# A change to a kernel

A Trainium2 kernel in raw Bass. Each change is traced through the code before it is run; then its result is given, and at the end why.

## The inputs

The reference program's inputs, by name, type and shape:

~~~text
x: float32 [16, 112, 256]
cond_1024: float32 [16, 256]
ctx_1024: float32 [16, 375, 256]
L0_xcond_attn1_wq: float32 [256, 1024]
L0_xcond_attn1_wk: float32 [256, 1024]
L0_xcond_attn1_wv: float32 [256, 1024]
L0_xcond_attn1_wo: float32 [1024, 256]
L0_xcond_attn1_bo: float32 [256]
L0_xcond_attn2_wq: float32 [256, 1024]
L0_xcond_attn2_wk: float32 [256, 1024]
L0_xcond_attn2_wv: float32 [256, 1024]
L0_xcond_attn2_wo: float32 [1024, 256]
L0_xcond_attn2_bo: float32 [256]
L0_xcond_ff_w1: float32 [256, 2048]
L0_xcond_ff_b1: float32 [2048]
L0_xcond_ff_w2: float32 [1024, 256]
L0_xcond_ff_b2: float32 [256]
L0_xcond_norm1_w: float32 [256, 512]
L0_xcond_norm1_b: float32 [512]
L0_xcond_norm2_w: float32 [256, 512]
L0_xcond_norm2_b: float32 [512]
L0_xcond_norm3_w: float32 [256, 512]
L0_xcond_norm3_b: float32 [512]
L0_ffn_router_w: float32 [256, 64]
L0_ffn_shared_gate_w: float32 [256, 128]
L0_ffn_shared_up_w: float32 [256, 128]
L0_ffn_shared_down_w: float32 [128, 256]
L0_ffn_expert_gate_k: float32 [64, 256, 128]
L0_ffn_expert_up_k: float32 [64, 256, 128]
L0_ffn_expert_down_k: float32 [64, 128, 256]
L1_xcond_ln1_w: float32 [256]
L1_xcond_ln1_b: float32 [256]
L1_xcond_ln2_w: float32 [256]
L1_xcond_ln2_b: float32 [256]
L1_xcond_Wq: float32 [1024, 256]
L1_xcond_Wkv: float32 [2048, 256]
L1_xcond_Wo: float32 [256, 1024]
L1_ffn_W1: float32 [8, 256, 1024]
L1_ffn_b1: float32 [8, 1024]
L1_ffn_W2: float32 [8, 1024, 256]
L1_ffn_b2: float32 [8, 256]
L1_ffn_Wr: float32 [256, 8]
L1_ffn_br: float32 [8]
~~~

## The kernel

This version passes the check below. Parts that the changes do not touch are left out, as marked.

~~~python
from contextlib import ExitStack
import concourse.bass as bass
from concourse import mybir
F32 = mybir.dt.float32
I32 = mybir.dt.int32
ALU = mybir.AluOpType
ACT = mybir.ActivationFunctionType
AXX = mybir.AxisListType.X
PE, DVE = mybir.EngineType.PE, mybir.EngineType.DVE
B, T, D = 16, 112, 256
S = 375
H, DH = 16, 64
INNER = H * DH
P = 128
# ... lines 15 to 61 left out
    def __init__(self, turn, i, unroll=4):
        self.turn = unroll // 4 * turn + i // 4
# ... lines 64 to 66 left out
def build(nc, a, out, stop=None):
    with ExitStack() as ctx:
# ... lines 69 to 76 left out
        ident = sb("ident", [P, P])
# ... lines 78 to 118 left out
        before = sb("before", [P, P])
# ... lines 120 to 188 left out
        psG = ps("psG", [P, 4, 512])
        psT = ps("psT", [P, 2, 512])
        psO = ps("psO", [P, 2, 512])
# ... lines 192 to 226 left out
        def inverse_root(engine, chain, y, var, t, v):
            chain(engine.tensor_scalar(v, var, EPS, None, ALU.add))
            chain(engine.tensor_scalar(y.bitcast(I32), v.bitcast(I32), -0.5, RSQRT_SEED, ALU.mult, ALU.add))
            for _ in range(3):
# ... lines 231 to 234 left out
        def inverse_root_column(engine, note, chain, y, var, t, v, eps=EPS, gain=64.0):
# ... lines 236 to 247 left out
        class Signals:
            def __init__(self, n, ring):
# ... lines 250 to 284 left out
                    self.idT_full = sem("idT_full")
# ... lines 286 to 305 left out
                self.xg_in = [sem(f"xg_in{n}_{i}") for i in range(4)]
                self.ring_in = [sem(f"ring_in{n}_{i}") for i in range(ring)]
                self.y_stored = [sem(f"y_stored{n}_{i}") for i in range(4)]
# ... lines 309 to 312 left out
        def scores1(u):
            return psG[0:T, 1 + 2 * u, 0:4 * T] if u < 2 else psT[0:T, u - 2, 0:4 * T]
        def turned1(u):
            return psG[0:T, 1 + 2 * u, 0:4 * T] if u < 2 else psT[0:T, u - 2, 0:4 * T]
# ... lines 317 to 322 left out
        def pair_bank(order, slot, i):
            return psT[:, i, :] if slot == 2 else psG[:, order[slot][i], :]
# ... lines 325 to 342 left out
        def _(sp):
# ... lines 344 to 473 left out
        def _(pool):
            nc.gpsimd.memset(ident[:], 0.0).then_inc(consts, 1)
            pool.wait_ge(consts, 1)
            nc.gpsimd.affine_select(out=ident[:], in_=ident[:], compare_op=ALU.not_equal, fill=1.0, base=0,
# ... lines 478 to 702 left out
            def batchL(b, turned, routed):
# ... lines 704 to 707 left out
                if routed:
                    scatter1(b - 3, routed > 1)
# ... lines 710 to 729 left out
        def _(pe):
# ... lines 731 to 733 left out
            def bank_for_act():
# ... lines 735 to 737 left out
                return psG[:, act.turn, :]
            def bank_for_dve():
# ... lines 740 to 742 left out
                return psG[:, 2 + dve.turn, :]
# ... lines 744 to 752 left out
            def only_act():
                n = act.next()
                pe.wait_ge(act_evac, n - 1)
                return psG[:, 0, :]
            def only_dve():
                n = dve.next()
                pe.wait_ge(dve_evac, n - 1)
                return psG[:, 2, :]
            def spread_half(spread, g, bank):
                pe.wait_ge(rinv_ready, sums.next())
                for p in range(4):
                    mm = nc.tensor.transpose(bank[:, p * T:(p + 1) * T],
                                             spread[:, 8 * g + 2 * p:8 * g + 2 * p + 2, :].rearrange("t h d -> t (h d)"),
                                             ident[0:T, 0:T])
# ... lines 767 to 775 left out
            def self_turn(u):
                pe.wait_ge(rinv_ready, sums.next())
                for j in range(4):
                    mm = nc.tensor.transpose(turned1(u)[:, j * T:(j + 1) * T], probs[:, u, j * T:(j + 1) * T],
                                             ident[0:T, 0:T])
                mm.then_inc(probsT_ready, 1)
            def self_outputs(g):
                pe.wait_ge(copied_dve, cd.now() + g + 1)
                pe.wait_ge(copied_act, ca.now() + g + 1)
                for j in range(4):
                    for i in range(2):
                        h = 8 * g + 2 * j + i
                        mm = nc.tensor.matmul(psO[DH * i:DH * i + DH, g, j * T:(j + 1) * T], v1[0:T, 0, h * DH:(h + 1) * DH],
                                              probsT[0:T, g, i, j * T:(j + 1) * T], start=True, stop=True)
                mm.then_inc(outputs_ready, 1)
            def attention(order, qT, kT, v, keys, size, spread, banks={}, fill=None, late=None):
# ... lines 792 to 806 left out
                                         stop=True).then_inc(scores_ready, 1)
                def turn(u):
                    if u == 0 and "T" in banks:
                        pe.wait_ge(*banks["T"])
                    for i in range(2):
                        pe.wait_ge(probs_ready, u0 + 2 * u + i + 1)
                        for c, (k0, kn) in enumerate(ch):
                            ke = kn + kn % 2
                            mm = nc.tensor.transpose(pair_bank(order, turned_slot(u), i)[0:ke, c * T:(c + 1) * T],
                                                     probs[:, 2 * (u % 2) + i, k0:k0 + ke], ident[0:T, 0:T])
                        mm.then_inc(probsT_ready, 1)
                def outputs(u):
                    pe.wait_ge(copied_dve, d0 + u + 1)
                    pe.wait_ge(copied_act, a0 + u + 1)
                    if u in free_for_outputs:
                        pe.wait_ge(*free_for_outputs[u])
                    for c, (k0, kn) in enumerate(ch):
                        for i in range(2):
                            h = 2 * u + i
                            mm = nc.tensor.matmul(psO[DH * i:DH * i + DH, u // 4, (u % 4) * T:(u % 4 + 1) * T],
                                                  v[0:kn, c, h * DH:(h + 1) * DH],
                                                  probsT[0:kn, u % 2, i, c * T:(c + 1) * T],
                                                  start=(c == 0), stop=(c == len(ch) - 1))
                    if u % 4 == 3:
                        mm.then_inc(outputs_ready, 1)
                for k in range(0, PAIRS, 2):
                    scores(k)
                    scores(k + 1)
                    if k == 0 and late:
                        free_for_scores, free_for_outputs = late()
                    if k:
                        outputs(k - 2)
                        outputs(k - 1)
                    turn(k)
                    turn(k + 1)
                if fill:
                    fill(0)
                outputs(PAIRS - 2)
                outputs(PAIRS - 1)
                for g in range(2):
                    spread_half(spread, g, psT[:, g, :])
                if fill:
                    fill(1)
                unit.next(H)
                ca.next(PAIRS)
                cd.next(PAIRS)
                scaled.next(2)
            def project_T(wt, hT, n0, nchunks, bank):
                for j in range(nchunks):
                    for c in range(DC):
                        mm = nc.tensor.matmul(bank[:, j * T:(j + 1) * T], wt[:, c, n0 + j * P:n0 + (j + 1) * P],
                                              hT[:, c, :], start=(c == 0), stop=(c == DC - 1))
                return mm
            def keys_T(wt, n0, j, src, n, bank):
                for c in range(DC):
                    mm = nc.tensor.matmul(bank[:, 0:n], wt[:, c, n0 + j * P:n0 + (j + 1) * P], src[:, c, 0:n],
                                          start=(c == 0), stop=(c == DC - 1))
                return mm
            def values(wt, n0, src, k0, kn, half, bank):
                for c in range(DC):
                    mm = nc.tensor.matmul(bank[0:kn, 0:512], src[:, c, k0:k0 + kn],
                                          wt[:, c, n0 + half * 512:n0 + (half + 1) * 512],
                                          start=(c == 0), stop=(c == DC - 1))
                return mm
            def project_out(wo, oT_, n, turned=True, plain=False):
                bank = bank_for_dve()
                for c in range(n):
                    if plain and c == 0:
                        pe.wait_ge(scale_ready, scaled.next())
                    elif turned and c % 4 == 0:
                        pe.wait_ge(oT_ready, outs.next())
                    mm = nc.tensor.matmul(bank[0:T, 0:D], oT_[:, c, :], wo[:, c, :], start=(c == 0), stop=(c == n - 1))
                mm.then_inc(dve_full, 1)
# ... lines 880 to 885 stand in the diff
                    mm = nc.tensor.transpose(bank[:, c * T:(c + 1) * T], hn[:, c * P:(c + 1) * P], ident[0:T, 0:T])
                mm.then_inc(act_full, 1)
            def half_qk(w, name, side):
                if first:
                    pe.wait_ge(w_in[name], 16)
                if side == 0:
                    project_T(w, hT1, 0, 4, bank_for_act()).then_inc(act_full, 1)
                else:
                    project_T(w, hT1, 512, 4, bank_for_dve()).then_inc(dve_full, 1)
            def keys2(j, alone=False):
                if j % 2 == 0:
                    keys_T(wk2, 0, j, ctxT, S, only_act() if alone else bank_for_act()).then_inc(act_full, 1)
                else:
                    keys_T(wk2, 0, j, ctxT, S, only_dve() if alone else bank_for_dve()).then_inc(dve_full, 1)
            def values2(c, alone=False, sides=(0, 1)):
                if 0 in sides:
                    values(wv2, 0, ctxT, c * SC, SC, 0, only_act() if alone else bank_for_act()).then_inc(act_full, 1)
                if 1 in sides:
                    values(wv2, 0, ctxT, c * SC, SC, 1, only_dve() if alone else bank_for_dve()).then_inc(dve_full, 1)
            def val1():
                if first:
                    pe.wait_ge(w_in["v1"], 16)
                values(wv1, 0, hT1, 0, T, 0, bank_for_act()).then_inc(act_full, 1)
                values(wv1, 0, hT1, 0, T, 1, bank_for_dve()).then_inc(dve_full, 1)
            nw = wview(16384, 6, 512)
            def affine_terms(bank, n0, n1):
                for n in range(n0, n1):
                    for j in range(4):
                        for c in range(DC):
                            at = (4 * (n - n0) + j) * B
                            mm = nc.tensor.matmul(bank[:, at:at + B], nw[:, 2 * n + c, j * P:(j + 1) * P], condT[:, c, :],
                                                  start=(c == 0), stop=(c == DC - 1))
                return mm
            pe.wait_ge(consts, 2)
            pe.wait_ge(first_in, 48)
            pe.wait_ge(w_in["nw"], 16)
            affine_terms(bank_for_dve(), 0, 1).then_inc(dve_full, 1)
            affine_terms(psO[:, 0, :], 1, 3).then_inc(aff_full, 1)
            first = True
            pe.wait_ge(stats_done, 1)
            transpose_h(hn1)
            pe.wait_ge(act_evac, act.now())
            for side in range(2):
                half_qk(wq1, "q1", side)
            for side in range(2):
                half_qk(wk1, "k1", side)
            val1()
            first = False
            pe.wait_ge(ctx_in, 16)
            pe.wait_ge(w_in["k2"], 16)
            for j in range(4):
                keys2(j)
            def tile_T(r):
                pe.wait_ge(S0.normed, r + 1)
                for c in range(DC):
                    mm = nc.tensor.transpose(psT[:, 0, c * T:(c + 1) * T], hrow[:, c * P:(c + 1) * P], ident[0:T, 0:T])
                mm.then_inc(S0.route_a, 1)
            def tile_logits(r):
                pe.wait_ge(S0.hT_ready, r + 1)
                for c in range(DC):
                    mm = nc.tensor.matmul(psT[0:T, 1, 0:64], hTt[:, c, :], rw0[:, c, :], start=(c == 0), stop=(c == DC - 1))
                mm.then_inc(S0.logits_full, 1)
            def tile_ranks(r):
                pe.wait_ge(S0.mask_ok, r + 1)
                nc.tensor.matmul(psT[0:T, 0, 0:64], ones[0:T, 0:T], cumr[:], start=True, stop=False)
                nc.tensor.matmul(psT[0:T, 0, 0:64], before[0:T, 0:T], mskr[:], start=False,
                                 stop=True).then_inc(S0.ranks_full, 1)
            def self_attention():
                before_a, before_d = act.now(), dve.now()
                keys2(4, True)
                pe.wait_ge(act_evac, before_a)
                pe.wait_ge(dve_evac, before_d)
                self_scores(0)
# ... lines 959 to 974 left out
            def late_queries():
                dve.next()
                project_T(wq2, hT2, 512, 4, psO[:, 1, :]).then_inc(dve_full, 1)
                return {PAIRS // 2: (dve_evac, dve.now())}
            def next_keys():
                pe.wait_ge(act_evac, act.now())
                dve.next()
                project_T(wk1, hT1, 0, 4, psO[:, 0, :]).then_inc(dve_full, 1)
                return {0: (dve_evac, dve.now())}
            def batch(b, begin, last):
# ... lines 985 to 1032 left out
                if last:
                    keep_busy(psO[:, 0, :], 5)
# ... lines 1035 to 1047 left out
                if last:
                    keep_busy(psO[:, 0, :], 1)
# ... lines 1050 to 1068 left out
            def shared_up(g, k):
                for c in range(DC):
                    n = GT if g < 3 else GT - T
                    mm = nc.tensor.matmul(psG[:, 2 * (g % 2) + k, 0:n], shw[:, 256 * c + P * k:256 * c + P * (k + 1)],
                                          hTall[:, c, GT * g:GT * g + n], start=(c == 0), stop=(c == DC - 1))
                if g == 3:
                    for c in range(DC):
                        mm = nc.tensor.matmul(psG[:, 2 * (g % 2) + k, GT - T:GT],
                                              shw[:, 256 * c + P * k:256 * c + P * (k + 1)], hTt[:, c, :],
                                              start=(c == 0), stop=(c == DC - 1))
                mm.then_inc(S0.sh_gu, 1)
            def shared_down(g):
                pe.wait_ge(S0.sh_h, g + 1)
                if g:
                    pe.wait_ge(S0.sh_done, 2 * g)
                for i in range(4):
                    mm = nc.tensor.matmul(psO[0:T, i // 2, D * (i % 2):D * (i % 2) + D], hS[:, g, T * i:T * (i + 1)],
                                          shw[:, 512:768], start=True, stop=True)
                    if i % 2:
                        mm.then_inc(S0.sh_y, 1)
            pe.wait_ge(sh_in, 16)
            pe.wait_ge(S0.sh_rows, 16)
            pe.wait_ge(act_evac, act.now())
            shared_up(0, 0)
            shared_up(0, 1)
            pe.wait_ge(dve_evac, dve.now())
            shared_up(1, 0)
            tile_T(B - 1)
            tile_logits(B - 1)
            shared_up(1, 1)
            tile_ranks(B - 1)
            shared_down(0)
            shared_up(2, 0)
            shared_up(2, 1)
            def tables0():
                s, E, NB_ = S0, L0E.E, L0E.NP
                pe.wait_ge(s.slots_ok, B)
                nc.tensor.matmul(psT[0:E, 1, 100:101], cumr[:], ones[0:T, 0:1], start=True, stop=True).then_inc(s.counts_full, 1)
                pe.wait_ge(s.blocks_ok, 1)
                nc.tensor.matmul(psT[:, 1, 128:128 + E], bmat[0:E, :], before[0:E, 0:E], start=True, stop=True)
                nc.tensor.matmul(psT[0:E, 1, 192:194], upto[0:E, 0:E], ecol[0:E, 1:3], start=True,
                                 stop=True).then_inc(s.incl_full, 1)
                pe.wait_ge(s.incl_ok, 1)
                nc.tensor.matmul(psT[0:1, 0, 64:64 + NB_], ecol[0:E, 2:3], gmat[0:E, 0:NB_], start=True, stop=True)
                nc.tensor.matmul(psT[0:1, 0, 352:352 + E], ones[0:E, 0:1], gmat[0:E, NB_:NB_ + E], start=True, stop=True)
                nc.tensor.matmul(psT[0:1, 0, 416:416 + E], ecol[0:E, 1:2], gmat[0:E, NB_ + E:NB_ + 2 * E], start=True,
                                 stop=True)
                for i, n in enumerate((P, L0E.NBLK - P)):
                    for k in range(2):
                        at = 2 * P * i + k
                        mm = nc.tensor.matmul(psT[0:n, 0, 496 + 4 * i + k:497 + 4 * i + k], gmat[0:E, at:at + 2 * n - 1:2],
                                              ecol[0:E, 6:7], start=True, stop=True)
                mm.then_inc(s.rows_full, 1)
            def shared():
                s = S0
                pe.wait_ge(s.sh_h, 2)
                shared_up(3, 0)
                shared_up(3, 1)
                shared_down(1)
                shared_down(2)
                keep_busy(psG[:, 0, :], 4)
                pe.wait_ge(s.idrow_ok, 1)
                nc.tensor.transpose(psT[:, 0, 368:496], idrowf0[:, 0, :], ident[:]).then_inc(s.idT_full, 1)
                shared_down(3)
                pe.wait_ge(s.idrow_ok, 2)
                nc.tensor.transpose(psT[:, 1, 208:208 + L0E.NBLK - P], idrowf0[0:L0E.NBLK - P, 1, :],
                                    ident[0:L0E.NBLK - P, 0:L0E.NBLK - P]).then_inc(s.idT_full, 1)
            def tile_T1(r):
                pe.wait_ge(S1.normed, r + 1)
                for c in range(DC):
                    mm = nc.tensor.transpose(psT[:, 0, c * T:(c + 1) * T], hrow[:, c * P:(c + 1) * P], ident[0:T, 0:T])
                mm.then_inc(S1.route_a, 1)
            def tile_logits1(r):
                pe.wait_ge(S1.hT_ready, r + 1)
                for c in range(DC):
                    mm = nc.tensor.matmul(psT[0:T, 1, 0:L1E.E], hTt[:, c, :], rw1[:, c, :], start=(c == 0), stop=(c == DC - 1))
                mm.then_inc(S1.logits_full, 1)
            def tile_ranks1(r):
                pe.wait_ge(S1.mask_ok, r + 1)
                nc.tensor.matmul(psT[0:T, 0, 0:L1E.E], ones[0:T, 0:T], cum1, start=True, stop=False)
                nc.tensor.matmul(psT[0:T, 0, 0:L1E.E], before[0:T, 0:T], msk1, start=False,
# ... lines 1150 to 1161 stand in the diff
                nc.tensor.matmul(psT[0:1, 0, 416:416 + E], ecol[0:E, 1:2], gmat[0:E, NB_ + E:NB_ + 2 * E], start=True,
# ... lines 1163 to 1168 stand in the diff
            loaded_rank = pe.alloc_register("loaded_rank")
            def load_rank(j, i, l):
                pe.reg_load(loaded_rank, brow[0:1, bass.ds(j, 1)])
                pe.reg_alu(ranks[i], loaded_rank, 0, ALU.max)
            def rank_at(i, l):
                return pe.snap(ranks[i], min_val=0, max_val=l.E - 1)
            def blocks0(l, s):
                pe.wait_ge(s.tables, 1)
                pe.wait_ge(s.sh_done, B // 2)
                pe.wait_ge(s.ids_in, 1)
                pe.sem_inc(s.y_full, 1)
                half = l.piece
                slots = [pe.alloc_register(f"ring_slot{i}") for i in range(UNROLL)]
                def weights(c, i, k):
                    if k:
                        return lower[i % UNROLL][:, 256 * c:256 * c + 256]
                    slot = pe.snap(slots[i % UNROLL], min_val=0, max_val=(l.R - 1) * l.wsize)
                    return W[:, bass.ds(RING + slot + 256 * c, 256)]
                def load_upper(j, i):
                    pe.reg_load((slots[i % UNROLL], slots[(i + 1) % UNROLL]), urow[0:1, bass.ds(j, 2)])
                def pair(turn, i, lo, hi=0):
                    if hi < 1:
                        if lo >= 1:
                            pe.wait_ge(s.xT_done, At(turn, i, UNROLL).j)
                        for k in range(i, i + 2):
                            j = At(turn, k, UNROLL)
                            pe.wait_ge(s.xg_in[j.m], 16 * (j.turn + 1))
                            for c in range(DC):
                                mm = nc.tensor.transpose(psG[:, j.m2, c * P:(c + 1) * P], xg0[:, j.m, c * P:(c + 1) * P],
                                                         ident[:])
                            mm.then_inc(s.xT_full, 1)
                            if lo == 0 or (lo == 1 and k == i):
                                keep_busy(psG[:, 3, 256:512], 2)
                        load_upper(At(turn, i, UNROLL).j, i)
                    if lo >= 2:
                        for k in range(i - 4, i - 2):
                            j = At(turn, k, UNROLL)
                            pe.wait_ge(s.h_done, j.j + 1)
                            nc.tensor.transpose(psT[:, j.m2, 0:P], hh[:, j.m2, :], ident[:]).then_inc(s.hT_full, 1)
                    if lo >= 1 and hi < 2:
                        for k in range(i - 2, i):
                            j = At(turn, k, UNROLL)
                            pe.wait_ge(s.xT_done, j.j + 1)
                            pe.wait_ge(s.up_copied, j.j + 1)
                            for c in range(DC):
                                for h in range(2):
                                    mm = nc.tensor.matmul(psG[half * h:half * h + half, 2 + j.m2, 0:256],
                                                          xT0[:, j.m, c, half * h:half * h + half], weights(c, k, h),
                                                          start=(c == 0), stop=(c == DC - 1))
                            mm.then_inc(s.gu_full, 1)
                    if lo >= 2:
                        for k in range(i - 4, i - 2):
                            j = At(turn, k, UNROLL)
                            pe.wait_ge(s.hT_done, j.j + 1)
                            pe.wait_ge(s.down_copied, j.j + 1)
                            if not (isinstance(j.j, int) and j.j < 2):
                                pe.wait_ge(s.y_done, j.j - 1)
                            for h in range(2):
                                mm = nc.tensor.matmul(psO[half * h:half * h + half, j.m2, 0:D],
                                                      hhT[:, j.m2, half * h:half * h + half], weights(2, k, h),
                                                      start=True, stop=True)
                            mm.then_inc(s.y_full, 1)
                for i in range(0, UNROLL, 2):
                    pair(0, i, i // 2)
                with pe.Fori(1, l.NBLK // UNROLL) as turn:
                    for i in range(0, UNROLL, 2):
                        pair(turn, i, 2)
                for i in range(0, 4, 2):
                    pair(l.NBLK // UNROLL, i, 2, i // 2 + 1)
            def blocks1(l, s):
                pe.wait_ge(s.tables, 1)
                pe.sem_inc(s.y_full, 1)
                def step(turn, i, lo, hi=0):
                    j = At(turn, i)
                    if hi < 1:
                        pe.wait_ge(s.xg_in[j.m], 16 * (j.turn + 1))
                        if lo >= 1:
                            pe.wait_ge(s.xT_done, j.j)
                        for c in range(DC):
                            mm = nc.tensor.transpose(psT[:, 0, c * P:(c + 1) * P], xg[:, j.m, c * P:(c + 1) * P],
                                                     ident[:])
                        mm.then_inc(s.xT_full, 1)
                    j = At(turn, i - 1)
                    if lo >= 1 and hi < 2:
                        pe.wait_ge(s.xT_done, j.j + 1)
                        pe.wait_ge(s.up_copied, j.j + 1)
                        up(s, j)
                    j = At(turn, i - 2)
                    if lo >= 2:
                        if not (isinstance(j.j, int) and j.j < 2):
                            pe.wait_ge(s.y_done, j.j)
# ... lines 1260 to 1265 stand in the diff
                    for i in range(4):
                        step(turn, i, 4)
                for i in range(L1RUN % 4 + 2):
                    step(L1RUN // 4, i, 4, max(0, i + 1 - L1RUN % 4))
            def ring_at(l, rank):
                return (rank + 2) % 4 * l.wsize
            def up(s, j):
                for f in range(8):
                    for c in range(DC):
                        mm = nc.tensor.matmul(psG[:, 2 * j.m2 + f // 4, f % 4 * P:(f % 4 + 1) * P],
                                              up1[:, j.m2, 1024 * c + P * f:1024 * c + P * (f + 1)], xT[:, j.m2, c, :],
                                              start=(c == 0), stop=(c == DC - 1))
                    if f % 4 == 3:
                        mm.then_inc(s.gu_full, 1)
            def down(l, s, j, rank):
                base = ring_at(l, rank)
                for f in range(8):
                    if f % 4 == 0:
                        pe.wait_ge(s.h_done, 2 * j.j + f // 4 + 1)
                    mm = nc.tensor.matmul(psO[:, j.m2, 0:D], h1T[:, j.m2, f * P:(f + 1) * P],
                                          W[:, bass.ds(base + 2048 + 256 * f, 256)], start=(f == 0), stop=(f == 7))
                mm.then_inc(s.y_full, 1)
            tables0()
            shared()
            blocks0(L0E, S0)
            def transpose_kv(b):
                pe.wait_ge(lat_ready, b + 1)
                for c in range(DC):
                    bank = bank_for_act() if c == 0 else bank_for_dve()
                    for i in range(NS):
                        nc.tensor.transpose(bank[:, i * SC:(i + 1) * SC], ctxn[:, i, c * P:(c + 1) * P],
                                            ident[0:SC, 0:SC])
                    nc.tensor.transpose(bank[:, S:KV], latn[:, c * P:(c + 1) * P],
                                        ident[0:T, 0:T]).then_inc(act_full if c == 0 else dve_full, 1)
            def late_kv(b):
                pe.wait_ge(lat_ready, b + 1)
                for c in range(DC):
                    n = act.next() if c == 0 else dve.next()
                    for i in range(NS):
                        nc.tensor.transpose(psO[:, 1 - c, i * SC:(i + 1) * SC], ctxn[:, i, c * P:(c + 1) * P],
                                            ident[0:SC, 0:SC])
                    nc.tensor.transpose(psO[:, 1 - c, S:KV], latn[:, c * P:(c + 1) * P],
                                        ident[0:T, 0:T]).then_inc(act_full if c == 0 else dve_full, 1)
                return {}, {0: (dve_evac, dve.now()), PAIRS // 2: (act_evac, act.now())}
            def keysL():
                for j in range(IC):
                    if j % 2 == 0:
                        keys_T(wkvL, 0, j, ctxT, KV, bank_for_act()).then_inc(act_full, 1)
                    else:
                        keys_T(wkvL, 0, j, ctxT, KV, bank_for_dve()).then_inc(dve_full, 1)
            def valuesL(c):
                k0, kn = chunks(KV, KC)[c]
                values(wkvL, INNER, ctxT, k0, kn, 0, bank_for_act()).then_inc(act_full, 1)
                values(wkvL, INNER, ctxT, k0, kn, 1, bank_for_dve()).then_inc(dve_full, 1)
            def queriesL():
                lat = ctxT[:, :, S:KV]
                project_T(wqL, lat, 0, 4, bank_for_act()).then_inc(act_full, 1)
                project_T(wqL, lat, 512, 4, bank_for_dve()).then_inc(dve_full, 1)
            def rest_L(r=None):
                valuesL(1)
                queriesL()
                if r is not None:
                    tile_logits1(r)
                valuesL(2)
                valuesL(3)
                if r is not None:
                    tile_ranks1(r)
            def transpose_context(b):
                pe.wait_ge(S0.ctx0_ready, b + 1)
                for c in range(DC):
                    bank = bank_for_act() if c == 0 else bank_for_dve()
                    for i in range(NS):
                        mm = nc.tensor.transpose(bank[:, i * SC:(i + 1) * SC], ctxn[:, i, c * P:(c + 1) * P],
                                                 ident[0:SC, 0:SC])
                    mm.then_inc(act_full if c == 0 else dve_full, 1)
            def transpose_latents(b):
                pe.wait_ge(lat_ready, b + 1)
                for c in range(DC):
                    bank = bank_for_act() if c == 0 else bank_for_dve()
                    nc.tensor.transpose(bank[:, 0:T], latn[:, c * P:(c + 1) * P],
# ... lines 1346 to 1363 stand in the diff
                else:
                    banks = held(0, 0)
# ... lines 1366 to 1375 stand in the diff
                    valuesL(0)
                project_out(woL, oT, IC)
                if routed:
                    tile_T1(b - 1)
# ... lines 1380 to 1386 stand in the diff
                act.enter(b - 1, ACTL_JOBS)
                dve.enter(b - 1, DVEL_JOBS)
                unit.enter(b - 1, 16)
                ca.enter(b - 1, 8)
                cd.enter(b - 1, 8)
                outs.enter(b - 1, 2)
                sums.enter(b - 1, 2)
                scaled.enter(b - 1, 2)
                batchL(b, True, True)
            for t in (act, dve, unit, ca, cd, outs, sums, scaled):
# ... lines 1397 to 1405 stand in the diff
        @block.scalar
        def _(act):
            jobs, unit, scaled, made = Tally(), Tally(), Tally(), Tally()
            def filled(alone=False):
                wait_apart(act, act_full, jobs.next())
                return psG[:, 0 if alone else jobs.turn, :]
            def spread_half(g, bank):
                act.wait_ge(scale_full, scaled.next())
                nc.scalar.activation(scaleS[:, g], bank[:, 0:4 * T], ACT.Copy).then_inc(scale_ready, 1)
            def self_exps(u):
                act.wait_ge(max_ready, unit.now() + u + 1)
                for j, h in enumerate(HEADS1[u]):
                    e = nc.scalar.activation(probs[:, u, j * T:(j + 1) * T], scores1(u)[:, j * T:(j + 1) * T],
                                             ACT.Exp, bias=nmax[:, h:h + 1])
                e.then_inc(probs_ready, 1)
            def self_copy(u):
                act.wait_ge(probsT_ready, unit.now() + u + 1)
                nc.scalar.activation(probsT[0:T, u // 2, u % 2, :], turned1(u), ACT.Copy).then_inc(copied_act, 1)
            def self_output():
                act.wait_ge(outputs_ready, made.next())
                nc.scalar.activation(oT[:, 0:4, :].rearrange("p c t -> p (c t)"), psO[:, 0, 0:4 * T],
                                     ACT.Copy).then_inc(scale_ready, 1)
                made.next(3)
            def attention(order, keys, size, late=None):
                nb = len(chunks(keys, size))
                u0 = unit.now()
                def exp(u, i):
                    act.wait_ge(max_ready, u0 + 2 * u + i + 1)
                    h = 2 * u + i
                    nc.scalar.activation(probs[:, 2 * (u % 2) + i, 0:keys], pair_bank(order, scores_slot(u), i)[0:T, 0:keys],
                                         ACT.Exp, bias=nmax[:, h:h + 1],
                                         accum_out=rsum[:, h:h + 1]).then_inc(probs_ready, 1)
                def copy(u):
                    act.wait_ge(probsT_ready, u0 + 2 * u + 2)
                    nc.scalar.activation(probsT[0:size, u % 2, 1, 0:nb * T],
                                         pair_bank(order, turned_slot(u), 1)[0:size, 0:nb * T],
                                         ACT.Copy).then_inc(copied_act, 1)
                for k in range(0, PAIRS, 2):
                    for u in (k, k + 1):
                        exp(u, 0)
                        exp(u, 1)
                    copy(k)
                    copy(k + 1)
                    if late and k < 4:
                        late(k // 2 + 2)
                unit.next(H)
                for g in range(2):
                    spread_half(g, psT[:, g, :])
            def copy4(dst, scale=None):
                bank = filled()
                kw = {"scale": scale} if scale else {}
                nc.scalar.activation(dst, bank[:, 0:4 * T].rearrange("p (j t) -> p j t", j=4), ACT.Copy,
                                     **kw).then_inc(act_evac, 1)
            def affine(hT, n, b):
                bank = filled()
                for c in range(DC):
                    e = nc.scalar.activation(hT[:, c, :], bank[:, c * T:(c + 1) * T], ACT.Identity,
                                             bias=aff[:, 4 * n + 2 + c, bass.ds(b, 1)],
                                             scale=aff[:, 4 * n + c, bass.ds(b, 1)])
                e.then_inc(act_evac, 1)
            def keys2(j, alone=False):
                bank = filled(alone)
                nc.scalar.activation(kT2[:, j, 0:S], bank[:, 0:S], ACT.Copy).then_inc(act_evac, 1)
            def values2(c, alone=False):
                bank = filled(alone)
                nc.scalar.activation(v2[0:SC, c, 0:512], bank[0:SC, :], ACT.Copy).then_inc(act_evac, 1)
            def val1():
                bank = filled()
                nc.scalar.activation(v1[0:T, 0, 0:512], bank[0:T, :], ACT.Copy).then_inc(act_evac, 1)
            act.wait_ge(consts, 2)
            nc.scalar.activation(warm[:], ident[0:1, 0:1], ACT.Identity)
            act.wait_ge(aff_done, 1)
            affine(hT1, 0, 0)
# ... lines 1479 to 1486 left out
            def batch(b, begin, last):
                nc.scalar.activation(warm[:], ident[0:1, 0:1], ACT.Exp)
# ... lines 1489 to 1535 left out
            def shared_silu(g):
# ... lines 1537 to 1539 left out
                nc.scalar.activation(sgS[:, g % 2, :], psG[:, 2 * (g % 2), 0:GT], ACT.Silu).then_inc(S0.sh_sg, 1)
            shared_silu(0)
            shared_silu(1)
            nc.scalar.activation(warm[:], ident[0:1, 0:1], ACT.Exp)
# ... lines 1544 to 1555 left out
            def blocks0(l, s):
# ... lines 1557 to 1572 left out
                def silu(j):
                    act.wait_ge(s.gu_full, j.j + 1)
                    nc.scalar.activation(sg[:, j.m2, :], psG[:, 2 + j.m2, 0:P], ACT.Silu).then_inc(s.sg_done, 1)
                read_rank(0, 0)
                def pair(turn, i, lo, hi=0):
# ... lines 1578 to 1584 left out
                    if lo >= 2:
                        for k in range(i - 4, i - 2):
# ... lines 1587 to 1589 left out
                            nc.scalar.activation(ysb0[:, j.m, :], psO[:, j.m2, 0:D], ACT.Copy).then_inc(s.y_done, 1)
# ... lines 1591 to 1601 left out
            def blocks1(l, s):
                loaded_rank1 = act.alloc_register("loaded_rank_gelu")
                ranks1 = [act.alloc_register(f"rank_gelu{i}") for i in range(2)]
                def step(turn, i, lo, hi=0):
# ... lines 1606 to 1610 left out
                    if lo >= 1 and hi < 2:
                        rank = act.snap(ranks1[(i - 1) % 2], min_val=0, max_val=l.E - 1)
                        for h in range(2):
                            act.wait_ge(s.gu_full, 2 * j.j + h + 1)
                            for f in range(4 * h, 4 * h + 4):
                                e = nc.scalar.activation(h1T[:, j.m2, f * P:(f + 1) * P],
                                                         psG[:, 2 * j.m2 + h, f % 4 * P:(f % 4 + 1) * P], ACT.Gelu,
# ... lines 1618 to 1635 left out
            def late_kv(b, s):
                if s == 2:
                    wait_apart(act, act_full, jobs.next())
                    nc.scalar.activation(ctxT[:, 0, 0:S], psO[:, 1, 0:S], ACT.Identity, bias=cols[:, LN1B:LN1B + 1],
                                         scale=cols[:, LN1W:LN1W + 1])
                if s == 3:
                    nc.scalar.activation(ctxT[:, 0, S:KV], psO[:, 1, S:KV], ACT.Identity,
                                         bias=affL[:, 2, bass.ds(b, 1)],
                                         scale=affL[:, 0, bass.ds(b, 1)]).then_inc(act_evac, 1)
# ... lines 1645 to 1674 left out
            def batchL(b, more, more2, first=False):
                attention(LATENT, KV, KC, (lambda s: late_kv(b + 1, s)) if more and not first else None)
                if first:
                    copy_kv(1)
                if more:
# ... lines 1680 to 1694 left out
        def _(dve):
# ... lines 1696 to 1703 left out
            def filled(alone=False):
                dve.wait_ge(dve_full, jobs.next())
                return psG[:, 2 if alone else 2 + jobs.turn, :]
# ... lines 1707 to 1744 left out
            affine_terms(psO[:, 0, :], 1, 3)
# ... lines 1746 to 1763 left out
            def scaled_outputs():
                for g in range(2):
                    dve.wait_ge(scale_ready, scaled.next())
                    dve.wait_ge(outputs_ready, halves.next())
                    nc.vector.tensor_tensor(oT[:, 4 * g:4 * g + 4, :].rearrange("p c t -> p (c t)"), psO[:, g, 0:4 * T],
# ... lines 1769 to 1781 left out
            def self_output():
                halves.next()
                dve.wait_ge(outputs_ready, halves.next())
                nc.vector.tensor_copy(oT[:, 4:8, :].rearrange("p c t -> p (c t)"), psO[:, 1, 0:4 * T]).then_inc(oT_ready, 1)
# ... lines 1786 to 1822 left out
            def late_queries():
                dve.wait_ge(dve_full, jobs.next())
                nc.vector.tensor_scalar(qT2[:, 4:8, :], psO[:, 1, 0:4 * T].rearrange("p (j t) -> p j t", j=4), QSCALE, None,
                                        ALU.mult).then_inc(dve_evac, 1)
            def next_keys():
                dve.wait_ge(dve_full, jobs.next())
                nc.vector.tensor_copy(kT1[:, 0:4, :], psO[:, 0, 0:4 * T].rearrange("p (j t) -> p j t",
# ... lines 1830 to 2018 left out
            def shared_product(g):
                dve.wait_ge(S0.sh_sg, g + 1)
                dve.wait_ge(S0.sh_gu, 2 * g + 2)
                nc.vector.tensor_tensor(hS[:, g, :], sgS[:, g % 2, :], psG[:, 2 * (g % 2) + 1, 0:GT],
                                        ALU.mult).then_inc(S0.sh_h, 1)
            def shared_add(g):
                for i in range(2):
                    b = 4 * g + 2 * i
                    dve.wait_ge(S0.sh_y, 2 * g + i + 1)
                    nc.vector.tensor_tensor(X[:, b:b + 2, :].rearrange("t b d -> t (b d)"), psO[0:T, i, :],
# ... lines 2029 to 2155 left out
            def tables1():
# ... lines 2157 to 2171 left out
                chain(nc.vector.tensor_tensor(pidf[0:NB_, 0:1], psO[0:NB_, 0, 0:1], pidf[0:NB_, 0:1], ALU.add))
# ... lines 2173 to 2181 left out
                nc.vector.tensor_scalar(ids[:, 0:NB_], psO[:, 1, 0:NB_], -1.0, 0.0, ALU.add, ALU.max).then_inc(s.ids_in, 1)
                chain(nc.vector.tensor_scalar(pad1[:], psO[:, 1, 0:NB_], 0.0, 2.0 * TOK, ALU.is_equal, ALU.mult))
                nc.vector.scalar_tensor_tensor(outs1[:], psO[:, 1, 0:NB_], -1.0, pad1[:], ALU.add,
                                               ALU.add).then_inc(s.ids_in, 1)
            def blocks0(l, s):
# ... lines 2187 to 2200 left out
                def pair(turn, i, lo, hi=0):
                    if hi < 1:
                        for k in range(i, i + 2):
                            j = At(turn, k, UNROLL)
                            dve.wait_ge(s.xT_full, j.j + 1)
                            nc.vector.tensor_copy(xT0[:, j.m], psG[:, j.m2, 0:DC * P].rearrange(
# ... lines 2207 to 2216 left out
                    if lo >= 1 and hi < 2:
                        for k in range(i - 2, i):
                            j = At(turn, k, UNROLL)
                            dve.wait_ge(s.sg_done, j.j + 1)
                            nc.vector.tensor_tensor(hh[:, j.m2, :], sg[:, j.m2, :], psG[:, 2 + j.m2, P:2 * P],
# ... lines 2222 to 2229 left out
            def blocks1(l, s):
# ... lines 2231 to 2236 left out
                def step(turn, i, lo, hi=0):
# ... lines 2238 to 2249 left out
                    if lo >= 2:
# ... lines 2251 to 2253 left out
                        nc.vector.tensor_tensor(ysb[:, j.m, :], psO[:, j.m2, 0:D], bias(i - 2, 4096, 256),
# ... lines 2255 to 2305 left out
            def ahead(b, more, i):
# ... lines 2307 to 2311 left out
                if more and i >= 2:
# ... lines 2313 to 2320 left out
            def late_kv(b):
                dve.wait_ge(dve_full, jobs.next())
                nc.vector.tensor_scalar(ctxT[:, 1, 0:S], psO[:, 0, 0:S], cols[:, LN1W + 1:LN1W + 2],
                                        cols[:, LN1B + 1:LN1B + 2], ALU.mult, ALU.add)
                nc.vector.tensor_scalar(ctxT[:, 1, S:KV], psO[:, 0, S:KV], affL[:, 1, bass.ds(b, 1)],
                                        affL[:, 3, bass.ds(b, 1)], ALU.mult, ALU.add).then_inc(dve_evac, 1)
# ... lines 2327 to 2383 left out
            def batchL(b, more, more2, more3, turned=True):
                attention(LATENT, KV, KC, spreadL,
                          (lambda k, behind: context_pieces(b + 2, k, behind)) if more2 and turned else None,
                          (lambda: late_kv(b + 1)) if more and turned else None)
# ... lines 2388 to 2392 left out
                if more:
# ... lines 2394 to 2407 left out
                if more:
# ... lines 2409 to 2475 left out
~~~

## The check

Each version is built for the chip and then run in the instruction-level simulator with its race detector on. The run must end, and the outputs must be finite and agree with the reference within bounds. A version can fail by a data race, a semaphore race, a deadlock, NaN or inf, wrong values, a read of memory that it has not written, or a refusal by the build. The simulator fills memory that was never written with NaN and refuses most reads of bytes that still belong to an earlier tile.

## Change 1, to the kernel above

~~~diff
--- before.py
+++ after.py
@@ -880,6 +880,9 @@
             def keep_busy(out, n):
                 for _ in range(n):
                     nc.tensor.matmul(out, ident[:], W[:, 20992:20992 + 512][:, 0:out.shape[-1]], start=True, stop=True)
+            def keep_pace(out, n):
+                for _ in range(n):
+                    nc.tensor.matmul(out, ident[:], ident[:], start=True, stop=True)
             def transpose_h(hn):
                 bank = bank_for_act()
                 for c in range(DC):
@@ -1150,12 +1153,15 @@
                                  stop=True).then_inc(S1.ranks_full, 1)
             def tables1():
                 s, E, NB_ = S1, L1E.E, L1E.NBLK
+                keep_pace(psO[:, 1, 256:384], 3)
                 pe.wait_ge(s.slots_ok, B)
                 nc.tensor.matmul(psT[0:E, 1, 100:101], cum1, ones[0:T, 0:1], start=True, stop=True).then_inc(S0.counts_full, 1)
+                keep_pace(psO[:, 1, 256:384], 4)
                 pe.wait_ge(s.blocks_ok, 1)
                 nc.tensor.matmul(psT[:, 1, 128:128 + E], bmat[0:E, :], before[0:E, 0:E], start=True, stop=True)
                 nc.tensor.matmul(psT[0:E, 1, 192:194], upto[0:E, 0:E], ecol[0:E, 1:3], start=True,
                                  stop=True).then_inc(s.incl_full, 1)
+                keep_pace(psO[:, 1, 256:384], 3)
                 pe.wait_ge(s.incl_ok, 1)
                 nc.tensor.matmul(psT[0:1, 0, 64:64 + NB_], ecol[0:E, 2:3], gmat[0:E, 0:NB_], start=True, stop=True)
                 nc.tensor.matmul(psT[0:1, 0, 352:352 + E], ones[0:E, 0:1], gmat[0:E, NB_:NB_ + E], start=True, stop=True)
@@ -1163,6 +1169,7 @@
                                  stop=True)
                 nc.tensor.matmul(psO[0:NB_, 0, 0:1], gmat[0:E, 0:NB_], ecol[0:E, 6:7], start=True,
                                  stop=True).then_inc(S0.rows_full, 1)
+                keep_pace(psO[:, 1, 256:384], 12)
                 pe.wait_ge(S0.idrow_ok, 3)
                 nc.tensor.transpose(psO[:, 1, 0:NB_], idrowf[0:NB_, 0, :], ident[0:NB_, 0:NB_]).then_inc(S0.idT_full, 1)
             ranks = [pe.alloc_register(f"rank_of_block{i}") for i in range(4)]
@@ -1260,6 +1267,7 @@
                         down(l, s, j, rank_at((i - 2) % 4, l))
                     if hi < 1:
                         load_rank(At(turn, i).j, i % 4, l)
+                keep_pace(psO[:, 1, 256:384], 13)
                 for i in range(4):
                     step(0, i, i)
                 with pe.Fori(1, L1RUN // 4) as turn:
@@ -1346,18 +1354,24 @@
                                         ident[0:T, 0:T]).then_inc(act_full if c == 0 else dve_full, 1)
             pe.wait_ge(wL_in, 48)
             transpose_context(0)
+            keep_pace(psT[:, 0, 256:384], 4)
             evacuated()
             for j in range(0, IC, 2):
                 keys_T(wkvL, 0, j, ctxT, S, bank_for_act()).then_inc(act_full, 1)
                 keys_T(wkvL, 0, j + 1, ctxT, S, bank_for_dve()).then_inc(dve_full, 1)
             for c in range(NK - 1):
                 valuesL(c)
+            keep_pace(psT[:, 0, 256:384], 14)
             transpose_latents(0)
+            keep_pace(psT[:, 0, 256:384], 1)
             evacuated()
             queriesL()
             project_T(wkvL, ctxT[:, :, S:KV], 0, 4, bank_for_act()).then_inc(act_full, 1)
             project_T(wkvL, ctxT[:, :, S:KV], 512, 4, bank_for_dve()).then_inc(dve_full, 1)
             valuesL(NK - 1)
+            def wait_busy():
+                keep_pace(psO[:, 0, 256:384], 8)
+                return {}, {}
             def batchL(b, more, more2, routed=True):
                 if more:
                     banks = held(2, 2)
@@ -1366,10 +1380,12 @@
                 if routed:
                     banks["T"] = (S0.ranks_read, B + b - 1)
                 attention(LATENT, qT2, kT2, v2, KV, KC, spreadL, banks, None,
-                          (lambda: late_kv(b + 1)) if more and routed else None)
+                          wait_busy if not routed else (lambda: late_kv(b + 1)) if more else None)
                 dve.skip()
                 if not routed:
+                    keep_pace(psG[:, 1 - act.turn, 0:P], 4)
                     transpose_kv(1)
+                    keep_pace(psG[:, 1 - act.turn, 0:P], 4)
                     evacuated()
                 if more:
                     keysL()
@@ -1380,7 +1396,9 @@
                 if more:
                     rest_L(b - 1 if routed else None)
                 else:
+                    keep_pace(psO[:, 1, 256:384], 3)
                     tile_logits1(b - 1)
+                    keep_pace(psO[:, 1, 256:384], 5)
                     tile_ranks1(b - 1)
             batchL(0, True, True, False)
             with pe.Fori(1, B - 2) as b:
@@ -1397,9 +1415,12 @@
                 t.leave(B - 3)
             batchL(B - 2, True, False)
             batchL(B - 1, False, False)
+            keep_pace(psO[:, 1, 256:384], 12)
             pe.wait_ge(S0.ranks_read, 2 * B - 1)
             tile_T1(B - 1)
+            keep_pace(psO[:, 1, 256:384], 2)
             tile_logits1(B - 1)
+            keep_pace(psO[:, 1, 256:384], 5)
             tile_ranks1(B - 1)
             tables1()
             blocks1(L1E, S1)
~~~

### Trace

1. The hunks, in order.
- `keep_pace(out, n)`: new helper; n matmuls `ident[:]` by `ident[:]`, `start=True, stop=True`, no semaphore.
- `tables1`: bursts of 3, 4, 3 and 12 into `psO[:, 1, 256:384]`, around the waits on `slots_ok`, `blocks_ok`, `incl_ok`, `idrow_ok`.
- `blocks1`: 13 into `psO[:, 1, 256:384]`, before `step(0, 0, 0)`.
- Start of the latent layer: 4, 14 and 1 into `psT[:, 0, 256:384]`; `wait_busy` puts 8 into `psO[:, 0, 256:384]` and returns `{}, {}`.
- `batchL`: `late` becomes `wait_busy` when not routed; 4 and 4 into `psG[:, 1 - act.turn, 0:P]`.
- `batchL`, last batch: 3 and 5 into `psO[:, 1, 256:384]`.
- Tail after `batchL(B - 1, ...)`: 12, 2 and 5 into the same columns.

2. Operands of `keep_pace`. `ident` is [128, 128] in SBUF, so each product is 128 x 128; every output is 128 partitions by 128 columns (`256:384`, or `0:P` with P = 128), 512 bytes inside one 2 KiB bank. `keep_busy` already uses `ident[:]` as the stationary operand in fp32. The Pool engine writes `ident`, and PE waits `pe.wait_ge(consts, 2)` long before. The operands are legal and written. With `start=True` each burst also clears written-bits over its whole bank, so an open accumulation group in that bank would suffer. None of the bursts stands between a `start=True, stop=False` matmul and its partner: `tile_ranks1` has both of its matmuls inside one function, and it writes psT bank 0.

3. The psT bank 0 bursts. The last users before `transpose_context(0)` are the `blocks0` transposes into `psT[:, j.m2, 0:P]`. PE waits `pe.wait_ge(s.hT_done, j.j + 1)` for every block before its down matmul, so each reader is finished. For the last two blocks that happens in the closing `pair` calls. No layer-1 routing uses psT before `batchL(0, ..., False)`. The three bursts target a quiet bank, and later scores into psT follow on PE's own in-order queue. Nothing conflicts here.

4. `wait_busy` in `batchL(0)`. It is called at k = 0 after `scores(0)` and `scores(1)`. Is psO bank 0 still being read? The last reader is ACT's `nc.scalar.activation(ysb0[:, j.m, :], psO[:, j.m2, 0:D], ACT.Copy).then_inc(s.y_done, 1)` in `blocks0`. ACT is strict FIFO, and PE passes `evacuated()` after giving ACT `transpose_context(0)`; the body of `evacuated` is left out, but keys and values also need their banks back through `act_evac`. That evacuation is behind the `ysb0` copies on the same engine. The first `outputs` is later on PE. The empty dicts replace `free_for_scores` and `free_for_outputs`; `late_kv` also returns `{}` as its first value after the same `held(2, 2)`, and the initial values are left out. No fault is visible.

5. The psG bursts around `transpose_kv(1)`. Before them, `outputs(PAIRS - 2)` and `outputs(PAIRS - 1)` wait `copied_dve` and `copied_act` for the last pairs, so turned banks are read, and `turn` waits `probs_ready`, so scores are read by the exponentials. The spreads go to psT. Both ACT banks 0 and 1 are thus free. After `transpose_kv(1)` its c = 0 job occupies `psG[:, act.turn]` and c = 1 a bank at 2 or above; the second burst takes `1 - act.turn`, the other ACT bank. With turn 0 the burst writes bank 1, with turn 1 bank 0: never the pending one.

6. Last batch and tail, psO bank 1. Before them `project_out(woL, oT, IC)` waits `oT_ready` at c = 0 and c = 4. DVE forms `oT[:, 4 * g:4 * g + 4, :]` from `psO[:, g, 0:4 * T]`, so the second wait follows its read of bank 1. `tile_T1`, `tile_logits1` and `tile_ranks1` use psT. Bank 1 has no reader here.

7. `tables1` bursts. The first three run while DVE works on psT results. The burst of 12 runs after the `rows_full` matmul into `psO[0:NB_, 0, 0:1]`, which DVE reads from bank 0 (`pidf ... psO[0:NB_, 0, 0:1]`). Bank 0 against bank 1 does not collide. Then PE transposes `psO[:, 1, 0:NB_]` on its own queue and increments `idT_full`.

8. The `blocks1` burst. After that transpose DVE reads bank 1 three times: `ids[:, 0:NB_]` from `psO[:, 1, 0:NB_]`, then `pad1`, then `outs1`, the first and last with `.then_inc(s.ids_in, 1)`. PE meanwhile goes to `blocks1`: `pe.wait_ge(s.tables, 1)`, `pe.sem_inc(s.y_full, 1)`, then 13 matmuls into `psO[:, 1, 256:384]`. Does `s.tables` order them after the three reads? The `outs1` line is the last statement of DVE's `tables1`; `def blocks0` follows it. Any increment of `tables` inside that function stands before the reads, in lines left out. `blocks0` on PE waits both `s.tables` and `pe.wait_ge(s.ids_in, 1)`, which would be superfluous if `tables` implied the id reads. `blocks1` has no `ids_in` wait.

9. Did the old code need that wait? Its first PSUM write was the transpose into `psT[:, 0, ...]` after `xg_in[0]`. Its first write to psO bank 1 is `down` for j = 1, behind `s.xT_done` and `s.h_done`. The xT copy for layer 1 is left out; if DVE does it, as in `blocks0`, it comes after `outs1` in DVE order. So the old order came through later semaphores, and the burst now stands ahead of all of them.

10. Does the difference of columns save it? NB_ is at most 128, since it is a partition count in `pidf[0:NB_, ...]`, so bytes 0:NB_ and 256:384 are disjoint. The Trainium skill's PSUM page says that a TensorE write and a VectorE read of one bank and quadrant collide even at disjoint columns, and that guarding must go by bank x quadrant. Both accesses span all 128 partitions of bank 1. In time they overlap as well: PE has nothing to wait for after `idT_full` if `tables` is already 1, while DVE has three chained reads to make.

11. Weighing. Every other burst lands in a bank whose readers a printed wait has closed, apart from the unprinted parts named above. The burst in `blocks1` shares psO bank 1 with DVE's `ids`, `pad1` and `outs1` reads, and the only wait before it, `s.tables`, does not appear to cover them. Its increment is left out, so an increment after the id reads by another engine would save the version. The forecast is a PSUM bank conflict at the start of `blocks1`.

Verdict before the run: it fails with a data race (chance of passing: 29 in 100).

### Result

The version failed with a data race.

~~~text
PsumBankConflict: PSUM bank conflict (core 0): DVE READ(psO) and the earlier PE WRITE(psO) both use PSUM bank 7, partitions 0-31, and nothing orders them: the earlier instruction is PE instruction #10109 and engine DVE is only synchronized with PE instructions through #10100.
Prior Instruction I-6813 :  PE Matmult out=[dt.float32@psO_set+768:[[1024, 128], [1, 128]]] in=[dt.float32@ident_set:[[128, 128], [1, 128]], dt.float32@ident_set:[[128, 128], [1, 128]]] start_tensor_calc=True stop_tensor_calc=True tile_size=(128, 128) tile_position=(0, 0) 
Current Instruction I-13256 : DVE TensorScalarPtr wait:S[idT_full]>=3 out=[dt.int32@ids_set:[[144, 128], [1, 24]]] in=[dt.float32@psO_set+512:[[1024, 128], [1, 24]], -1, 0] op0=AluOpType.add reverse0=False op1=AluOpType.max reverse1=False apply_transpose=False is_tensor_scalar_addr=False is_scalar_tensor_tensor=False is_tensor_tensor_scan=False negate_second_output=False  update:S[ids_in1]++1
~~~

## Trying a fix

Step 8 found it: the PE write at psO+768, #10109, belongs to the burst of 13 in `blocks1`; the DVE read at psO+512 is `ids`, which waits `idT_full` >= 3. `psG[:, 0, 256:384]` needs no new wait: the last attention's readers of that bank are waited for.

~~~diff
--- before.py
+++ after.py
@@ -1268,5 +1268,5 @@
                     if hi < 1:
                         load_rank(At(turn, i).j, i % 4, l)
-                keep_pace(psO[:, 1, 256:384], 13)
+                keep_pace(psG[:, 0, 256:384], 13)
                 for i in range(4):
                     step(0, i, i)
~~~

The `ids`, `pad1` and `outs1` reads keep psO bank 1 to themselves until `down` for block 1. On psG bank 0, `probs_ready`, `copied_dve` and `copied_act` close the last attention's reads, `project_out` uses a bank from 2 up, and `up` follows on PE's queue. No count changes. The remaining risk is a left-out reader of that bank, or a later conflict that this stop hid; both look small. Chance of passing: 88 in 100.

The patched version passed the check.

The run confirms that psG bank 0 is free for the 13 matmuls, which stay ahead of `step(0, 0, 0)`; the patched version was not run on a chip. The patch cures the fault: it adds no wait and gives up no matmul and no overlap. No second place needed mending in the printed lines. The other bursts ran only together with this one, so no run proves them one by one.

## Why change 1 failed

The rule is the Trainium skill's, in its PSUM page: a TensorE write and a VectorE read of one bank and quadrant collide even at disjoint columns. If the two overlap on a chip, it raises `PSUM_COLLISION` and the read may return wrong data, so the kernel can fail on a chip too.

Before the change, PE's first later write to this bank was `down` for j = 1, behind `xT_done` and `h_done`.

The trace in hindsight. The forecast was right. Steps 8 to 10 decided it. Step 10 says bytes where `0:NB_` and `256:384` count fp32 columns. The result settles the doubt of step 8: `s.tables` does not order the burst behind even the first of the three reads. It also gives NB_ as 24, where step 10 had only a bound of 128. The remaining bursts stand unchanged in the patched version, so the simulator accepts those of steps 3 to 7. Step 8 inferred from the `ids_in` wait in `blocks0`, since the increment of `tables` is left out; step 4 left the body of `evacuated` and the initial dicts unseen, and step 9 the layer-1 xT copy.

To carry over. When filler matmuls are added, check for each target bank and quadrant, not for its columns, that semaphores order every VectorE or ScalarE read or write there either before the matmuls or after them.
